# A change to a kernel

A Trainium2 kernel in Tile for eight cores. Each change is traced through the code before it is run; then its result is given, and at the end why.

## The inputs

From the reference program:

~~~python
kernel_name = 'mk_prb_d2_jaxref_r8_179cee'
~~~

The reference program's inputs, by name, type and shape, before any split over the cores:

~~~text
L0_attn_x: bfloat16 [4, 1024, 128]
L0_attn_w_kv_down: bfloat16 [128, 128]
L0_attn_w_kv_up: bfloat16 [128, 2048]
L0_attn_w_q: bfloat16 [128, 1024]
L0_attn_w_out: bfloat16 [1024, 128]
L0_ffn_w_gate: bfloat16 [352, 128]
L0_ffn_w_up: bfloat16 [352, 128]
L0_ffn_w_down: bfloat16 [128, 352]
L1_attn_wq: bfloat16 [128, 128]
L1_attn_bq: bfloat16 [128]
L1_attn_wk: bfloat16 [128, 128]
L1_attn_bk: bfloat16 [128]
L1_attn_wv: bfloat16 [128, 128]
L1_attn_bv: bfloat16 [128]
L1_attn_wo: bfloat16 [128, 128]
L1_attn_bo: bfloat16 [128]
L1_attn_rel_bias: bfloat16 [32, 16]
L1_ffn_W1: bfloat16 [512, 128]
L1_ffn_b1: bfloat16 [512]
L1_ffn_W2: bfloat16 [128, 512]
L1_ffn_b2: bfloat16 [128]
~~~

## The kernel

This version passes the check below. Parts that the changes do not touch are left out, as marked.

~~~python
import numpy as np
from concourse import bass, mybir
from concourse.libnrt import (
    PhysicalAddress,
    get_dma_mask_from_physical,
    logical_to_physical_core_id,
    TRN2_NUM_CORES_PER_NODE as NODE,
)
AF = mybir.ActivationFunctionType
ALU = mybir.AluOpType
AX = mybir.AxisListType
F32, F16, BF, U32, I32 = (mybir.dt.float32, mybir.dt.float16, mybir.dt.bfloat16, mybir.dt.uint32, mybir.dt.int32)
GROUPS = [list(range(8))]
NEG = -1.0e30
S8 = float(np.sqrt(8.0))
# ... lines 16 to 28 left out
def _phys(arm, rank):
    base = arm.logical - arm.logical % 8
    return logical_to_physical_core_id((base + rank) % NODE, arm.node_id_4, trn_type="TRN2")
# ... lines 32 to 38 left out
def _n_engines(arm, src, dst):
    return bin(get_dma_mask_from_physical(_phys(arm, src), _phys(arm, dst))).count("1")
def _buckets():
    r = np.arange(-127, 257)
    n = r
    nf = np.maximum(n, 1).astype(np.float32)
    large = 16 + (np.log(nf / np.float32(16)) / np.float32(np.log(8.0)) * np.float32(16)).astype(np.int32)
    large = np.minimum(large, 31)
    return np.maximum(np.where(n < 16, n, large), 0)
def kernel(tc, ins, outs):
    nc = tc.nc
    out = outs[0]
    mm = nc.tensor.matmul
    V, A, G = nc.vector, nc.scalar, nc.gpsimd
    import ml_dtypes
    eye = np.eye(128)
    kk, qq = np.meshgrid(np.arange(128), np.arange(128), indexing="ij")
    mT = np.where(kk > qq, NEG, 0.0)
    c_f32 = nc.inline_tensor(eye.astype(np.float32), name="c_eye32")
# ... lines 58 to 64 stand in the diff
            sel[64 * p + h, h, :] = 1.0
    c_sel = nc.inline_tensor(sel.astype(np.float16), name="c_sel")
    bk = _buckets()
    oh = (np.arange(32)[:, None] == bk[None, :]).astype(np.float32)
    oh[31, :] -= 1.0
    c_oh = nc.inline_tensor(oh.astype(ml_dtypes.bfloat16), name="c_oh")
    qL = np.zeros((5, 4, 4, 32))
    kL = np.zeros((5, 4, 4, 32))
    kL[0, :, :, 8] = 1.0
    for r in range(4):
        qL[1 + r, :, :, 9 + r] = S8
    qR = np.zeros((2, 5, 512))
    kR = np.zeros((5, 1024))
    qR[:, 0] = 1.0
# ... lines 79 to 84 left out
    c_qL = nc.inline_tensor(qL.reshape(5, 512).astype(np.float16), name="c_qL")
    c_kL = nc.inline_tensor(kL.reshape(5, 512).astype(np.float16), name="c_kL")
    c_qR = nc.inline_tensor(qR.reshape(10, 512).astype(np.float16), name="c_qR")
    c_kR = nc.inline_tensor(kR.astype(np.float16), name="c_kR")
    vm = np.zeros((128, 2), np.float32)
    for v in range(2):
        vm[(np.arange(128) // 32) % 2 == v, v] = 1.0 / S8
    c_vm = nc.inline_tensor(vm, name="c_vm")
    hf = np.zeros((2, 128, 1), np.float32)
    hf[1] = 1.0
    c_hf = nc.inline_tensor(hf.reshape(256, 1), name="c_hf")
    from contextlib import ExitStack
    with ExitStack() as es:
        cp = es.enter_context(tc.sbuf_pool(name="cp", bufs=1))
        wk2 = es.enter_context(tc.sbuf_pool(name="wk2", bufs=2))
# ... lines 100 to 130 stand in the diff
        wdn = T([128, 176], BF, "wdn")
        nc.sync.dma_start(out=wdn[:], in_=ins["L0_ffn_w_down"][:, :])
        wo0 = T([128, 4, 128], BF, "wo0")
        nc.sync.dma_start(out=wo0[:], in_=ins["L0_attn_w_out"][:, :].rearrange("(c p) n -> p c n", p=128))
        wl1raw = {}
        for nm in ("wq", "wk", "wv", "wo"):
            wl1raw[nm] = T([128, 128], BF, "l1" + nm)
            nc.sync.dma_start(out=wl1raw[nm][:], in_=ins["L1_attn_" + nm][:, :])
        rb = T([32, 16], BF, "rb")
        nc.sync.dma_start(out=rb[:], in_=ins["L1_attn_rel_bias"][:, :])
        coh = T([32, 384], BF, "coh")
        nc.sync.dma_start(out=coh[:], in_=c_oh[:, :])
        flip = T([128, 2, 128], F16, "flip")
        nc.sync.dma_start(out=flip[:].rearrange("p a b -> p (a b)"), in_=c_flip[:, :])
        hfl = T([128, 1], F32, "hfl")
        nc.sync.dma_start(out=hfl[:], in_=c_hf[bass.ds(h_s * 128, 128), :])
# ... lines 147 to 152 left out
        bqk = T([1, 2, 128], BF, "bqk")
        nc.sync.dma_start(out=qLt[:].rearrange("r a b c -> r (a b c)"), in_=c_qL[:, :])
        nc.sync.dma_start(out=kLt[:].rearrange("r a b c -> r (a b c)"), in_=c_kL[:, :])
        nc.sync.dma_start(out=qRt[:], in_=c_qR[bass.ds(h_s * 5, 5), :])
        nc.sync.dma_start(out=kRt[:], in_=c_kR[:, :])
        nc.sync.dma_start(out=bqk[:, 0, :], in_=ins["L1_attn_bq"][:].unsqueeze(0))
        nc.sync.dma_start(out=bqk[:, 1, :], in_=ins["L1_attn_bk"][:].unsqueeze(0))
        wt1 = T([128, 4, 128], BF, "w1w")
        nc.sync.dma_start(out=wt1[:], in_=ins["L1_ffn_W1"][:, :].rearrange("(c p) n -> p c n", p=128))
        wt2 = T([128, 4, 128], BF, "w2w")
        nc.sync.dma_start(out=wt2[:], in_=ins["L1_ffn_W2"][:, :].rearrange("p (c n) -> p c n", c=4))
        b1 = T([128, 4], BF, "b1")
        bvc = T([128, 1], BF, "bvc")
        bob2 = T([1, 2, 128], BF, "bob2")
        with nc.allow_non_contiguous_dma(reason="bias columns"):
            nc.sync.dma_start(out=b1[:], in_=ins["L1_ffn_b1"][:].rearrange("(c p) -> p c", p=128))
            nc.sync.dma_start(out=bvc[:], in_=ins["L1_attn_bv"][:].unsqueeze(1))
        nc.sync.dma_start(out=bob2[:, 0, :], in_=ins["L1_attn_bo"][:].unsqueeze(0))
        nc.sync.dma_start(out=bob2[:, 1, :], in_=ins["L1_ffn_b2"][:].unsqueeze(0))
        rx = T([128, 8, 128], F16, "rx")
        gat = T([128, 8, 4, 128], BF, "gat")
        V.memset(gat[:], 0.0)
        ones32 = T([128, 128], F32, "ones32")
        G.memset(ones32[:], 1.0)
        mneg = [T([128, 128], F16, f"mneg{i}") for i in range(2)]
        for i in range(2):
            G.memset(mneg[i][:], 0.0)
# ... lines 180 to 210 stand in the diff
            y = wk2.tile([P, nb, 16], F32, tag="qy", name=nm + "y")
            def scale():
                am = T([P, nb], F32, nm + "am")
                V.tensor_reduce(out=am[:], in_=x3, axis=AX.X, op=ALU.max, apply_absolute_value=True)
                V.tensor_scalar(out=sc[:], in0=am[:], scalar1=float(np.float32(1.0 / 6.0)), scalar2=1e-12, op0=ALU.mult, op1=ALU.max)
                rc = T([P, nb], F32, nm + "rc")
                V.tensor_scalar(out=rc[:], in0=sc[:], scalar1=1.0 + 2.0**-22, scalar2=None, op0=ALU.mult)
                V.reciprocal(rc[:], rc[:])
                G.tensor_tensor(out=y[:], in0=x3, in1=bc(rc[:]), op=ALU.mult)
            def round_():
# ... lines 221 to 234 stand in the diff
            ps0 = l0.enter_context(tc.psum_pool(name="ps0", bufs=2))
            pp0 = l0.enter_context(tc.sbuf_pool(name="pp0", bufs=5))
            def big(name):
                return ps0.tile([128, 1024], F32, tag="st", bufs=3, name=name)
            def small(name, dt=F32, tag="m"):
                return ps0.tile([128, 512 if dt == F32 else 1024], dt, tag=tag, bufs=1, name=name)
            xn = T([128, 8, 128], F32, "xn", "x32")
            xn16 = T([128, 8, 128], F16, "xn16", "x16")
            xnT = T([128, 1024], F16, "xnT", "xT")
            latT = T([128, 1024], F16, "latT")
            qT = T([128, 4, 1024], F16, "qT", "qT")
            kT = T([128, 4, 1024], F16, "kT", "kT")
            oT = T([128, 8, 512], F16, "oT")
# ... lines 248 to 287 stand in the diff
                V.reciprocal(rcs[:, j, 4 * par : 4 * par + 4], po[:, :, 64])
                V.tensor_tensor(out=o16s[j][:].rearrange("p a b d -> p (a b) d")[:, hs, :], in0=po[:, :, 0:64], in1=rcs[:, j, 4 * par : 4 * par + 4].unsqueeze(2).to_broadcast([128, 4, 64]), op=ALU.mult)
            o16s = {}
            def true_tile(j):
                mg = true_max(j)
                p = small("pm", F16)
                nc.tensor.transpose(p[:, 0:128], mg[:], id16[:])
                mt = wk2.tile([128, 128], F16, tag="mt", name="mt")
                V.tensor_copy(mt[:], p[:, 0:128])
                true_exp(j, mt)
            def true_banks(j, par):
                hs = [2 * c + par for c in range(4)]
                off = [(h, i) for h in hs for i in range(j)]
                return [[(h, j) for h in hs]] + [off[4 * b : 4 * b + 4] for b in range(len(off) // 4)]
            def true_max(j):
                mp = wk2.tile([128, 8, 8], F32, tag="mp", name="mp")
                for b in range(j + 1):
                    for par in range(2):
                        bl = true_banks(j, par)[b]
                        tl = big("s")
                        if b == 0:
                            mm(tl[:, 0:512], idbf, mskN.unsqueeze(1).to_broadcast([128, 4, 128]), start=True, stop=False)
                        for n, (h, i) in enumerate(bl):
                            mm(tl[:, blk(n)], qT[rows(par), h // 2, blk(j)], kT[rows(par), h // 2, blk(i)], start=(b > 0 and n == 0), stop=(n == 3))
                        t3 = tl[:, 0:512].rearrange("p (n k) -> p n k", n=4)
                        if b == 0:
                            V.tensor_reduce(out=mp[:, par::2, j], in_=t3, axis=AX.X, op=ALU.max)
                        else:
                            for n, (h, i) in enumerate(bl):
                                V.tensor_reduce(out=mp[:, h, i : i + 1], in_=tl[:, blk(n)], axis=AX.X, op=ALU.max)
                mg = mneg[j % 2]
                V.tensor_reduce(out=mg[:, 0:8], in_=mp[:, :, 0 : j + 1], axis=AX.X, op=ALU.max, negate=True)
# ... lines 320 to 349 stand in the diff
                    nc.tensor.transpose(p[:, blk(c)], o16s[j][:, c // 2, 2 * (c % 2) : 2 * (c % 2) + 2, :].rearrange("p a b -> p (a b)") , id16[:])
                V.tensor_copy(oT[:, j, :], p[:, 0:512])
            pend = []
            pos = {}
# ... lines 354 to 368 stand in the diff
                    j, c, pu = pend.pop(0)
                    if c == 0:
                        o16s[j] = wk2.tile([128, 2, 4, 64], F16, tag="o16", name="o16")
                    if c % 2 == 0:
                        pos[j] = small("po", tag="po")
                    po3 = pos[j][:, 0:260].rearrange("p (h d) -> p h d", h=4)
                    for par in range(2):
                        h = 2 * c + par
                        for i in range(j + 1):
                            mm(po3[:, 2 * (c % 2) + par, :], pu[:, par, blk(i)], v0[:, i, h, :], start=(i == 0), stop=(i == j))
                    if c % 2:
                        a = c // 2
                        normalise(j, po3, a, slice(4 * a, 4 * a + 4))
                    if c == 3:
                        late.append(j)
            late = []
            def attend(*todo):
                for j, c, *work in todo:
# ... lines 387 to 390 left out
                    if late and late[0] < j and c:
                        transpose_o(late.pop(0))
            def finish0(j):
                pf = small("pf")
                for c in range(4):
                    mm(pf[:, 0:128], oT[:, j, blk(c)], wo0[:, c, :], start=(c == 0), stop=False)
                for a in range(2):
                    mm(pf[:, 0:128], hqT[:, a, blk(j)], wdT[:, a, :], start=False, stop=(a == 1))
                V.tensor_copy(tx[:, j, :], pf[:, 0:128])
                G.tensor_tensor(out=xs[:, j, :], in0=xb[:, j, :], in1=tx[:, j, :], op=ALU.add)
# ... lines 401 to 404 left out
            q_wgu = quant(wgu[:].rearrange("p a (n s) -> p (a n) s", s=16), 88, 32, wguq[:].rearrange("p a (n s) -> p (a n) s", s=16), "qwg")
            q_wdn = quant(wdn[:].rearrange("p (n s) -> p n s", s=16), 128, 11, wdq[:].rearrange("p (n s) -> p n s", s=16), "qwd")
            def ffn_wgt():
                p = small("pwg")
                for a in range(4):
                    nc.tensor.transpose(p[:, 88 * a : 88 * a + 88], wguq[:, a, :], id32[0:88, 0:88])
                V.tensor_copy(wguT[:], p[:, 0:352])
            def ffn_wdt():
                p = small("pwd", F16)
                for a in range(2):
                    nc.tensor.transpose(p[0:88, blk(a)], wdq[:, 88 * a : 88 * a + 88], id16[:])
                V.tensor_copy(wdT[:], p[0:88, 0:256].rearrange("p (a b) -> p a b", a=2))
            hqT = T([88, 2, 1024], F16, "hqT")
            fx = {}
            def ffn_x(n):
                xq = fx["xq", n] = wk2.tile([128, 4, 128], F32, tag="xq", bufs=1, name="xq")
                fx["qx", n] = quant(xn[:, 4 * n : 4 * n + 4, :].rearrange("p a (n s) -> p (a n) s", s=16), 128, 32, xq[:].rearrange("p a (n s) -> p (a n) s", s=16), f"qx{n}")
                fx["qx", n][0]()
            def ffn_xt(n):
                xqT = fx["xqT", n] = wk2.tile([128, 512], F32, tag="xqT", bufs=1, name="xqT")
                p = small("pxq")
# ... lines 426 to 428 left out
                fx["hid", n] = wk2.tile([128, 4, 176], F32, tag="hid", bufs=1, name="hid")
            def ffn_gu(n, t):
# ... lines 431 to 435 left out
                th = wk2.tile([128, 2, 176], F32, tag="th", name="th")
# ... lines 437 to 439 left out
                V.scalar_tensor_tensor(out=hid[:, t : t + 2, :], in0=sg[:], scalar=0.5, in1=p3[:, :, 176:352], op0=ALU.mult, op1=ALU.mult)
            def ffn_h(n):
                hq = fx["hq", n] = wk2.tile([128, 4, 176], F16, tag="hq", bufs=1, name="hq")
                fx["qh", n] = quant(fx["hid", n][:].rearrange("p a (n s) -> p (a n) s", s=16), 128, 44, hq[:].rearrange("p a (n s) -> p (a n) s", s=16), f"qh{n}")
                fx["qh", n][0]()
            def ffn_ht(n, a):
                p = small("phq", F16)
                for t in range(4):
                    nc.tensor.transpose(p[0:88, blk(t)], fx["hq", n][:, t, 88 * a : 88 * a + 88], id16[:])
                V.tensor_copy(hqT[:, a, 512 * n : 512 * n + 512], p[0:88, 0:512])
            wl1 = {}
            twq = T([128, 4, 4, 32], BF, "twq")
            twk = T([128, 4, 4, 32], BF, "twk")
            G.memset(twq[:], 0.0)
            G.memset(twk[:], 0.0)
            def l1_weight(nm):
                p = small("pw" + nm, BF)
                nc.tensor.transpose(p[:, 0:128], wl1raw[nm][:], idbf)
                p4 = p[:, 0:128].rearrange("p (g i d) -> p g i d", g=4, i=4)
                if nm == "wq":
                    V.tensor_copy(twq[:, :, :, 0:8], p4)
                elif nm == "wk":
                    V.tensor_copy(twk[:, :, :, 0:8], p4)
                else:
                    wl1[nm] = T([128, 128], BF, "t" + nm)
                    V.tensor_copy(wl1[nm][:], p[:, 0:128])
            tab = T([128, 2, 16, 2, 128], F16, "tab")
            tabx = T([128, 2, 16, 128], F16, "tabx")
            def l1_tables():
                p = small("pvec")
                mm(p[0:16, 0:384], rb[:], coh[:], start=True, stop=True)
# ... lines 471 to 474 left out
                with nc.allow_non_contiguous_dma(reason="Toeplitz"):
                    for b_, x0 in ((0, 0), (1, 128)):
                        src = bass.AP(tensor=vd[:].tensor, offset=vd[:].offset + x0, ap=[[1, 128], [384, 16], [1, 128]])
                        nc.sync.dma_start(out=tab[:, 0, :, b_, :], in_=src)
                    for a in range(2):
                        nc.sync.dma_start(out=tab[64 * a : 64 * a + 64, 1], in_=tab[64 - 64 * a : 128 - 64 * a, 0])
                    for r in range(4):
                        nc.sync.dma_start(
                            out=kLt[1 + r : 2 + r, :, :, 9 + r : 10 + r].rearrange("r g i o -> r (g i) o"),
                            in_=vd[:, 0:1].unsqueeze(0),
                        )
                for a in range(2):
                    G.tensor_scalar(out=tabx[:, a], in0=tab[:, a, :, 1, :], scalar1=hfl[:, 0:1], scalar2=1.0, op0=ALU.mult, op1=ALU.mult)
                G.tensor_copy(qLt[0:1, :, :, 0:8], bqk[:, 0, :].rearrange("r (g i d) -> r g i d", g=4, i=4))
                G.tensor_copy(kLt[0:1, :, :, 0:8], bqk[:, 1, :].rearrange("r (g i d) -> r g i d", g=4, i=4))
            def ternary(w, nm):
                a = T([128, 4, 128], BF, nm + "a")
                def codes():
                    s1 = T([128, 1], F32, nm + "s1")
                    V.tensor_reduce(out=s1[:], in_=w[:].rearrange("p a b -> p (a b)"), axis=AX.X, op=ALU.add, apply_absolute_value=True)
                    p = small("pt" + nm)
                    mm(p[:, 0:1], ones32[:], s1[:], start=True, stop=True)
                    th = T([128, 2], F32, nm + "th")
# ... lines 498 to 505 stand in the diff
                        nc.tensor.transpose(p[:, blk(c)], a[:, c, :], idbf)
                    wts[nm] = T([128, 4, 128], BF, nm + "t")
                    V.tensor_scalar(out=wts[nm][:].rearrange("p a b -> p (a b)"), in0=p[:, 0:512], scalar1=-1.0, scalar2=None, op0=ALU.mult)
                return codes, turn
            tern1, tern2 = ternary(wt1, "w1"), ternary(wt2, "w2")
            wts = {}
            def l1_consts():
                b1f = wts["b1f"] = T([128, 4], F32, "b1f")
                G.tensor_copy(b1f[:], b1[:])
                p = small("pcr")
                mm(p[0:1, 0:128], bvc[:], wl1["wo"][:], start=True, stop=True)
                crow = wts["crow"] = T([1, 128], F32, "crow")
                V.tensor_tensor(out=crow[:], in0=p[0:1, 0:128], in1=bob2[:, 0, :], op=ALU.add)
                V.tensor_tensor(out=crow[:], in0=crow[:], in1=bob2[:, 1, :], op=ALU.add)
# ... lines 520 to 580 stand in the diff
                drain()
                transpose_o(7)
                finish0(7)
            w1t, w2t, b1f, crow = wts["w1"], wts["w2"], wts["b1f"], wts["crow"]
            ext = T([128, 2], F32, "ext")
            V.tensor_reduce(out=ext[:, 0:1], in_=rcs[:].rearrange("p a b -> p (a b)"), axis=AX.X, op=ALU.max)
            V.tensor_reduce(out=ext[:, 1:2], in_=rcs[:].rearrange("p a b -> p (a b)"), axis=AX.X, op=ALU.min)
            bad = T([128, 1], F32, "bad")
            V.tensor_scalar(out=bad[:], in0=ext[:, 0:1], scalar1=RC_HI, scalar2=None, op0=ALU.is_gt)
            V.scalar_tensor_tensor(out=bad[:], in0=ext[:, 1:2], scalar=RC_LO, in1=bad[:], op0=ALU.is_lt, op1=ALU.add)
            p = small("pbad")
            mm(p[0:1, 0:1], bad[:], ones32[:, 0:1], start=True, stop=True)
            nbad = T([1, 1], I32, "nbad")
            V.tensor_copy(nbad[:], p[0:1, 0:1])
            rv = nc.values_load(nbad[0:1, 0:1], min_val=0, max_val=256)
            with tc.If(rv > 0):
                for j in range(1, 8):
                    true_tile(j)
                    finish0(j)
            for arm in tc.SwitchCoreId([mybir.EngineType.Pool], n=4 * NODE):
                cc.remote_dma(rx[:], tx[:], remote_sem=cc.sems[0], **_route(arm, (arm.logical % 8) ^ 1))
# ... lines 602 to 608 stand in the diff
                return ps1.tile([128, 512 if dt == F32 else 1024], dt, tag="m", bufs=1, name=name)
            x1 = T([128, 8, 128], F32, "x1", "x32")
            xm16 = T([128, 8, 128], F16, "xm16", "x16")
            xmT = T([128, 1024], F16, "xmT", "xT")
            q1 = T([128, 2, 4, 512], F16, "q1", "qT")
            k1 = T([128, 4, 1024], F16, "k1", "kT")
# ... lines 615 to 621 stand in the diff
                    V.tensor_scalar(out=xm16[:, t, :], in0=x1[:, t, :], scalar1=mv[:, t, 0:1], scalar2=r[:, t : t + 1], op0=ALU.subtract, op1=ALU.mult)
                    A.activation(xm16[:, 4 + t, :], x1[:, 4 + t, :], AF.Identity, scale=r[:, 4 + t : 5 + t], bias=nmr[:, 4 + t : 5 + t])
                for n in range(2):
                    pt = (misc if n else big1)("pxmT", F16)
                    for t in range(4):
                        nc.tensor.transpose(pt[:, blk(t)], xm16[:, 4 * n + t, :], id16[:])
                    (A.copy if n else V.tensor_copy)(out=xmT[:, 512 * n : 512 * n + 512], in_=pt[:, 0:512])
            def proj_q(g, where=None):
                p = where or misc("pq1")
                mm(p[:, 0:512], twq[:, g].rearrange("p a b -> p (a b)"), xmT[:, 0:512], start=True, stop=False)
                mm(p[:, 0:512], qLt[:, g].rearrange("p a b -> p (a b)"), qRt[:], start=False, stop=True)
                for v in range(2):
                    A.activation(q1[:, v, g, :], p[:, 0:512], AF.Copy, scale=vmask[:, v : v + 1])
            def proj_k(g, n, where=None, eng=A):
                p = where or misc("pk1")
                s = slice(512 * n, 512 * n + 512)
                mm(p[:, 0:512], twk[:, g].rearrange("p a b -> p (a b)"), xmT[:, s], start=True, stop=False)
                mm(p[:, 0:512], kLt[:, g].rearrange("p a b -> p (a b)"), kRt[:, s], start=False, stop=True)
                (A.copy if eng is A else V.tensor_copy)(out=k1[:, g, s], in_=p[:, 0:512])
            def ffn1(c):
                p = big1("ph1")
                for d in range(2):
                    mm(p[:, 512 * d : 512 * d + 512], w1t[:, c + d, :], xmT[:, 0:512], start=True, stop=True)
                for d in range(2):
                    A.activation(g1[:, c + d, :], p[:, 512 * d : 512 * d + 512], AF.Gelu, bias=b1f[:, c + d : c + d + 1])
            def values1():
                p = big1("pv1")
                for t in range(8):
                    mm(p[:, blk(t)], xmT[:, blk(t)], wl1["wv"][:], start=(t % 4 == 0), stop=(t % 4 == 3))
                A.copy(out=v1[:, :, :, 0:8], in_=p[:].rearrange("p (t h d) -> p t h d", t=8, h=16))
            def rw(i):
                return slice(32 * i, 32 * i + 32)
            def rw2(u):
                return slice(64 * u, 64 * u + 64)
# ... lines 656 to 661 left out
            def maxes(d):
# ... lines 663 to 665 left out
                if (tt, v, n) == (0, 0, 0):
                    mps[s_] = wk2.tile([128, 2, 4, 2], F32, tag="mp1", name="mp1")
                tl = big1()
                bd = {t: "d", (t - 1) % 8: "s"}
                hit = [k for k in bd if k // 4 == n]
                def scores():
                    for u in range(2):
                        mm(tl[:, 512 * u : 512 * u + 512], q1[rw2(u), v, g, blk(t)], k1[rw2(u), g, 512 * n : 512 * n + 512], start=True, stop=(not hit))
                def band():
                    for m, k in enumerate(hit):
                        for x in range(2):
                            for u in range(2):
                                h = 4 * g + 2 * u + v
                                r = rw2(u)
                                tb = tab[r, x, h, 0, :] if bd[k] == "d" else sub(t, r, x, h)
# ... lines 681 to 695 left out
            def exps(a):
                s_, kk, v = a
                tp, g = steps[s_]
                t0 = 2 * tp
                qa = qaug[s_, v]
                tl = big1()
# ... lines 702 to 715 left out
                def band():
# ... lines 717 to 721 left out
                    pu = pp1.tile([128, 1024], BF, tag="pu1", name="pu1")
# ... lines 723 to 755 left out
            def fin1(tp, deep=False):
                o16 = o16s1.pop(tp)
# ... lines 758 to 792 left out
            with order():
# ... lines 794 to 810 left out
                fill = {0: [lambda: ffn1(0)], 1: [lambda: ffn1(2)], 3: [lambda: proj_q(1, big1("pq1"))], 5: [lambda: both_k(1)]}
# ... lines 812 to 821 left out
                put = lambda n, f, *a: slots[n].append(lambda: f(*a))
# ... lines 823 to 864 left out
~~~

## The check

Each version is built for the chip and then run in the instruction-level simulator with its race detector on. The run must end, and the outputs must be finite and agree with the reference within bounds. A version can fail by a data race, a semaphore race, a deadlock, NaN or inf, wrong values, a read of memory that it has not written, or a refusal by the build. The simulator fills memory that was never written with NaN and refuses most reads of bytes that still belong to an earlier tile. Tile gives a tile its slot at its first write; tiles of one tag take their slots in the order in which the code first writes them, while other ready work may be reordered; a deadlock over slots is found when the kernel is built.

## Change 1, to the kernel above

~~~diff
--- before.py
+++ after.py
@@ -58,7 +58,7 @@
     c_f16 = nc.inline_tensor(eye.astype(np.float16), name="c_eye16")
     fl = eye[::-1]
     c_flip = nc.inline_tensor(np.concatenate([fl, np.roll(fl, 64, 0)], 1).astype(np.float16), name="c_flip")
-    c_bf = nc.inline_tensor(np.concatenate([eye, mT, mT.T], 1).astype(ml_dtypes.bfloat16), name="c_bf")
+    c_bf = nc.inline_tensor(np.concatenate([eye, mT, mT.T, np.roll(eye, 64, 0), np.roll(mT, 64, 0)], 1).astype(ml_dtypes.bfloat16), name="c_bf")
     sel = np.zeros((128, 8, 128))
     for p in range(2):
         for h in range(8):
@@ -100,31 +100,36 @@
         dr = es.enter_context(tc.tile_pool(name="dr", bufs=1, space=bass.MemoryType.DRAM))
         def T(shape, dt, name, tag=None):
             return cp.tile(shape, dt, name=name, tag=tag or name)
-        pid_s = nc.sync.partition_id()
-        h_s = pid_s % 2
-        pid_v = nc.vector.partition_id()
-        h_v = pid_v % 2
+        wt = T([128, 512], BF, "wt")
+        G.memset(wt[:], 0.0)
+        epst = T([128, 1], F32, "epst")
+        G.memset(epst[:], 1e-5)
         xb = T([128, 8, 128], BF, "xb")
         xsrc = ins["L0_attn_x"][:, :, :].rearrange("b (t p) c -> p (b t) c", p=128)
-        nc.sync.dma_start(out=xb[:, 0:4, :], in_=xsrc[:, 0:4, :])
-        nc.scalar.dma_start(out=xb[:, 4:8, :], in_=xsrc[:, 4:8, :])
+        nc.sync.dma_start(out=xb[:, 0, :], in_=xsrc[:, 0, :])
         id16 = T([128, 128], F16, "id16")
         nc.scalar.dma_start(out=id16[:], in_=c_f16[:, :])
+        nc.sync.dma_start(out=xb[:, 1:4, :], in_=xsrc[:, 1:4, :])
         wkvd = T([128, 128], BF, "wkvd")
         nc.scalar.dma_start(out=wkvd[:], in_=ins["L0_attn_w_kv_down"][:, :])
         wq0 = T([128, 512], BF, "wq0")
         nc.scalar.dma_start(out=wq0[:], in_=ins["L0_attn_w_q"][:, :])
+        pid_s = nc.sync.partition_id()
+        h_s = pid_s % 2
         wkv = T([128, 2, 512], BF, "wkv")
         wsrc = ins["L0_attn_w_kv_up"]
         nc.sync.dma_start(out=wkv[:, 0, :], in_=wsrc[:, bass.ds(h_s * 512, 512)])
+        cbf = T([128, 5, 128], BF, "cbf")
+        nc.sync.dma_start(out=cbf[:], in_=c_bf[:, :].rearrange("p (a b) -> p a b", a=5))
+        idbf, mskT, mskN = cbf[:, 0, :], cbf[:, 1, :], cbf[:, 2, :]
+        nc.sync.dma_start(out=xb[:, 4:8, :], in_=xsrc[:, 4:8, :])
+        pid_v = nc.vector.partition_id()
+        h_v = pid_v % 2
+        id32 = T([128, 128], F32, "id32")
+        nc.sync.dma_start(out=id32[:], in_=c_f32[:, :])
         nc.sync.dma_start(out=wkv[:, 1, :], in_=wsrc[:, bass.ds(h_s * 512 + 1024, 512)])
-        cbf = T([128, 3, 128], BF, "cbf")
-        nc.sync.dma_start(out=cbf[:], in_=c_bf[:, :].rearrange("p (a b) -> p a b", a=3))
-        idbf, mskT, mskN = cbf[:, 0, :], cbf[:, 1, :], cbf[:, 2, :]
         csel = T([128, 8, 128], F16, "csel")
         nc.sync.dma_start(out=csel[:], in_=c_sel[:, :, :])
-        id32 = T([128, 128], F32, "id32")
-        nc.sync.dma_start(out=id32[:], in_=c_f32[:, :])
         wgu = T([88, 4, 128], BF, "wgu")
         nc.sync.dma_start(out=wgu[:, 0:2, :], in_=ins["L0_ffn_w_gate"][:, :].rearrange("(a p) c -> p a c", p=88))
         nc.sync.dma_start(out=wgu[:, 2:4, :], in_=ins["L0_ffn_w_up"][:, :].rearrange("(a p) c -> p a c", p=88))
@@ -180,31 +185,41 @@
         v0 = T([128, 8, 8, 65], F16, "v0")
         G.memset(v0[:, :, :, 64:65], 1.0)
         v1 = T([128, 8, 16, 32], F16, "v1")
-        V.memset(v1[:], 0.0)
-        G.memset(v1[:, :, :, 8:9], 1.0)
         mpad = [T([128, 2, 2, 4, 32], F16, f"mpad{i}") for i in range(2)]
         for i in range(2):
             G.memset(mpad[i][:], 0.0)
-        def ln_stats(src, n, nm):
+        G.memset(v1[:], 0.0)
+        G.memset(v1[:, :, :, 8:9], 1.0)
+        def ln_mv(src, n, nm):
             st = T([128, n, 6], F32, nm + "st")
             mv = T([128, n, 2], F32, nm + "mv")
             for t in range(n):
                 V.bn_stats(out=st[:, t, :], in_=src(t))
                 V.bn_aggr(out=mv[:, t, :], in_=st[:, t, :])
+            return mv
+        def ln_sqrt(mv, n, nm):
+            sd = T([128, n], F32, nm + "sd")
+            A.activation(sd[:], mv[:, :, 1], AF.Sqrt, bias=epst[:, 0:1])
+            return sd
+        def ln_rec(sd, n, nm):
+            r = T([128, n], F32, nm + "r")
+            V.reciprocal(r[:], sd[:])
+            return r
+        def ln_newton(E, mv, n, nm):
             v = T([128, n], F32, nm + "v")
-            V.tensor_scalar(out=v[:], in0=mv[:, :, 1], scalar1=1e-5, scalar2=None, op0=ALU.add)
+            E.tensor_scalar(out=v[:], in0=mv[:, :, 1], scalar1=1e-5, scalar2=None, op0=ALU.add)
             yi = T([128, n], I32, nm + "yi")
-            V.tensor_scalar(out=yi[:], in0=v[:].bitcast(I32), scalar1=1, scalar2=None, op0=ALU.arith_shift_right)
-            V.tensor_scalar(out=yi[:], in0=yi[:], scalar1=-1.0, scalar2=float(0x5F3759DF), op0=ALU.mult, op1=ALU.add)
+            E.tensor_scalar(out=yi[:], in0=v[:].bitcast(I32), scalar1=1, scalar2=None, op0=ALU.arith_shift_right)
+            E.tensor_scalar(out=yi[:], in0=yi[:], scalar1=-1.0, scalar2=float(0x5F3759DF), op0=ALU.mult, op1=ALU.add)
             cur = yi[:].bitcast(F32)
             a = T([128, n], F32, nm + "a")
             for it in range(2):
                 r = T([128, n], F32, f"{nm}r{it}")
-                V.scalar_tensor_tensor(out=a[:], in0=cur, scalar=-0.5, in1=cur, op0=ALU.mult, op1=ALU.mult)
-                V.tensor_tensor(out=a[:], in0=a[:], in1=v[:], op=ALU.mult)
-                V.scalar_tensor_tensor(out=r[:], in0=a[:], scalar=1.5, in1=cur, op0=ALU.add, op1=ALU.mult)
+                E.scalar_tensor_tensor(out=a[:], in0=cur, scalar=-0.5, in1=cur, op0=ALU.mult, op1=ALU.mult)
+                E.tensor_tensor(out=a[:], in0=a[:], in1=v[:], op=ALU.mult)
+                E.scalar_tensor_tensor(out=r[:], in0=a[:], scalar=1.5, in1=cur, op0=ALU.add, op1=ALU.mult)
                 cur = r[:]
-            return mv, r
+            return r
         def quant(x3, P, nb, out3, nm):
             bc = lambda ap: ap.unsqueeze(2).to_broadcast([P, nb, 16])
             sc = T([P, nb], F32, nm + "sc")
@@ -221,14 +236,14 @@
                 K = wk2.tile([P, nb, 16], F32, tag="qK", name=nm + "K")
                 V.tensor_scalar(out=K[:].bitcast(U32), in0=y[:].bitcast(U32), scalar1=EXPMASK, scalar2=None, op0=ALU.bitwise_and)
                 V.tensor_scalar(out=K[:], in0=K[:], scalar1=1.0, scalar2=1.5 * 2.0**22, op0=ALU.max, op1=ALU.mult)
-                V.tensor_tensor(out=y[:], in0=y[:], in1=K[:], op=ALU.add)
+                G.tensor_tensor(out=y[:], in0=y[:], in1=K[:], op=ALU.add)
                 G.tensor_tensor(out=y[:], in0=y[:], in1=K[:], op=ALU.subtract)
                 G.tensor_tensor(out=out3, in0=y[:], in1=bc(sc[:]), op=ALU.mult)
             return scale, round_
         blk = lambda i: slice(128 * i, 128 * i + 128)
         def warm(o):
             n = o.shape[-1]
-            mm(o, wq0[:, 0:128], wq0[:, 0:n], start=True, stop=True)
+            mm(o, wt[:, 0:128], wt[:, 0:n], start=True, stop=True)
         with tc.collective(replica_groups=GROUPS, shared_outs=[rx[:], gat[:]], sems=5) as cc:
             l0 = ExitStack()
             order = lambda: tc.manual_schedule(engines={mybir.EngineType.PE, mybir.EngineType.DVE, mybir.EngineType.Activation})
@@ -248,40 +263,42 @@
             tx = T([128, 8, 128], F16, "tx")
             xs = T([128, 8, 128], F32, "xs")
             rcs = T([128, 8, 8], F32, "rcs")
-            stats = {}
-            def ln0(n):
-                stats[n] = ln_stats(lambda t: xb[:, 4 * n + t, :], 4, f"ln0{n}")
-            def norm0(n):
-                mv, r = stats[n]
-                for t in range(4):
-                    V.tensor_scalar(out=xn16[:, 4 * n + t, :], in0=xb[:, 4 * n + t, :], scalar1=mv[:, t, 0:1], scalar2=r[:, t : t + 1], op0=ALU.subtract, op1=ALU.mult)
-                for t in range(4):
-                    G.tensor_scalar(out=xn[:, 4 * n + t, :], in0=xb[:, 4 * n + t, :], scalar1=mv[:, t, 0:1], scalar2=r[:, t : t + 1], op0=ALU.subtract, op1=ALU.mult)
             half = lambda n: slice(512 * n, 512 * n + 512)
-            def front_t(n):
+            toks = lambda t, n: slice(128 * t, 128 * (t + n))
+            def norm0(ts, mv, r):
+                for i, t in enumerate(ts):
+                    V.tensor_scalar(out=xn16[:, t, :], in0=xb[:, t, :], scalar1=mv[:, i, 0:1], scalar2=r[:, i : i + 1], op0=ALU.subtract, op1=ALU.mult)
+                for i, t in enumerate(ts):
+                    G.tensor_scalar(out=xn[:, t, :], in0=xb[:, t, :], scalar1=mv[:, i, 0:1], scalar2=r[:, i : i + 1], op0=ALU.subtract, op1=ALU.mult)
+            def copy(eng, out, in_):
+                (V.tensor_copy if eng is V else A.copy)(out=out, in_=in_)
+            def front_t(t0, n):
                 pt = small("pxT", F16)
-                for t in range(4):
-                    nc.tensor.transpose(pt[:, blk(t)], xn16[:, 4 * n + t, :], id16[:])
-                A.copy(out=xnT[:, half(n)], in_=pt[:, 0:512])
-            def front_l(n):
-                p = small("plat", tag="po")
-                mm(p[:], wkvd[:], xnT[:, half(n)], start=True, stop=True)
-                V.tensor_copy(latT[:, half(n)], p[:])
-            def front_q(n, c):
-                p = big("pq")
-                for d in range(2):
-                    mm(p[:, half(d)], wq0[:, blk(c + d)], xnT[:, half(n)], start=True, stop=True)
-                A.mul(qT[:, c : c + 2, half(n)], p[:].rearrange("p (c n) -> p c n", c=2), 0.125)
-            def front_k(n, c, eng):
-                p = big("pk")
-                for d in range(2):
-                    mm(p[:, half(d)], wkv[:, 0, blk(c + d)], latT[:, half(n)], start=True, stop=True)
-                (V.tensor_copy if eng is V else A.copy)(out=kT[:, c : c + 2, half(n)], in_=p[:].rearrange("p (c n) -> p c n", c=2))
+                for i in range(n):
+                    nc.tensor.transpose(pt[:, blk(i)], xn16[:, t0 + i, :], id16[:])
+                A.copy(out=xnT[:, toks(t0, n)], in_=pt[:, 0 : 128 * n])
+            def front_l(t0, n, eng):
+                p = small("plat", tag="m" if n == 4 else "po")
+                mm(p[:, 0 : 128 * n], wkvd[:], xnT[:, toks(t0, n)], start=True, stop=True)
+                copy(eng, latT[:, toks(t0, n)], p[:, 0 : 128 * n])
+            def front_qk(dst, wsb, src, t0, n, c0, eng, scale=None):
+                w = 128 if n == 1 else 512
+                m = 512 // w if n == 1 else 2
+                p = big("pqk")
+                for d in range(m):
+                    mm(p[:, w * d : w * d + 128 * n], wsb[:, blk(c0 + d)], src[:, toks(t0, n)], start=True, stop=True)
+                o, i = dst[:, c0 : c0 + m, toks(t0, n)], p[:, 0 : w * m].rearrange("p (c n) -> p c n", c=m)[:, :, 0 : 128 * n]
+                if scale:
+                    A.mul(o, i, scale)
+                else:
+                    copy(eng, o, i)
+            front_q = lambda t0, n, c0: front_qk(qT, wq0, xnT, t0, n, c0, A, 0.125)
+            front_k = lambda t0, n, c0, eng: front_qk(kT, wkv[:, 0], latT, t0, n, c0, eng)
             def front_v(t, eng):
                 p = big("pv")
                 for d in range(2):
                     mm(p[:, half(d)], latT[:, blk(t + d)], wkv[:, 1, :], start=True, stop=True)
-                (V.tensor_copy if eng is V else A.copy)(out=v0[:, t : t + 2, :, 0:64], in_=p[:].rearrange("p (t h d) -> p t h d", t=2, h=8))
+                copy(eng, v0[:, t : t + 2, :, 0:64], p[:].rearrange("p (t h d) -> p t h d", t=2, h=8))
             def rows(par):
                 return slice(64 * par, 64 * par + 64)
             def normalise(j, po, par, hs):
@@ -320,30 +337,36 @@
                 V.tensor_copy(mg[:, 64:72], mg[:, 0:8])
                 return mg
             def true_exp(j, mt):
-                o16s[j] = wk2.tile([128, 2, 4, 64], F16, tag="o16", name="o16")
                 for par in range(2):
-                    po = small("po", tag="po")
-                    po3 = po[:, 0:260].rearrange("p (h d) -> p h d", h=4)
-                    pus = {}
-                    for b in range(j + 1):
-                        bl = true_banks(j, par)[b]
-                        tl = big("st")
-                        if b == 0:
-                            mm(tl[:, 0:512], idbf, mskT.unsqueeze(1).to_broadcast([128, 4, 128]), start=True, stop=False)
-                        for n, (h, i) in enumerate(bl):
-                            mm(tl[:, blk(n)], kT[rows(par), h // 2, blk(i)], qT[rows(par), h // 2, blk(j)], start=(b > 0 and n == 0), stop=False)
-                        for n, (h, i) in enumerate(bl):
-                            mm(tl[:, blk(n)], csel[rows(par), h, :], mt[rows(par), :], start=False, stop=(n == 3))
-                        pu = wk2.tile([128, 512], BF, tag="put", bufs=8, name="put")
-                        A.activation(pu[:], tl[:, 0:512], AF.Exp)
-                        for n in range(4):
-                            pus[bl[n]] = pu[:, blk(n)]
-                    for c in range(4):
-                        h = 2 * c + par
-                        for i in range(j + 1):
-                            mm(po3[:, c, :], pus[(h, i)], v0[:, i, h, :], start=(i == 0), stop=(i == j))
-                    normalise(j, po3, par, slice(par, 8, 2))
+                    pus = true_scores(j, mt, par)
+                    true_values(j, par, pus, "po")
                 transpose_o(j)
+            def true_scores(j, mt, par):
+                pus = {}
+                for b in range(j + 1):
+                    bl = true_banks(j, par)[b]
+                    tl = big("st")
+                    if b == 0:
+                        mm(tl[:, 0:512], idbf, mskT.unsqueeze(1).to_broadcast([128, 4, 128]), start=True, stop=False)
+                    for n, (h, i) in enumerate(bl):
+                        mm(tl[:, blk(n)], kT[rows(par), h // 2, blk(i)], qT[rows(par), h // 2, blk(j)], start=(b > 0 and n == 0), stop=False)
+                    for n, (h, i) in enumerate(bl):
+                        mm(tl[:, blk(n)], csel[rows(par), h, :], mt[rows(par), :], start=False, stop=(n == 3))
+                    pu = wk2.tile([128, 512], BF, tag="put", bufs=8, name="put")
+                    A.activation(pu[:], tl[:, 0:512], AF.Exp)
+                    for n in range(4):
+                        pus[bl[n]] = pu[:, blk(n)]
+                return pus
+            def true_values(j, par, pus, tag):
+                if par == 0:
+                    o16s[j] = wk2.tile([128, 2, 4, 64], F16, tag="o16", name="o16")
+                po = small("po", tag=tag)
+                po3 = po[:, 0:260].rearrange("p (h d) -> p h d", h=4)
+                for c in range(4):
+                    h = 2 * c + par
+                    for i in range(j + 1):
+                        mm(po3[:, c, :], pus[(h, i)], v0[:, i, h, :], start=(i == 0), stop=(i == j))
+                normalise(j, po3, par, slice(par, 8, 2))
             def transpose_o(j):
                 p = small("poT", F16)
                 for c in range(4):
@@ -354,15 +377,18 @@
             def unit(j, c):
                 w = 128 * (j + 1)
                 tl = [big("st") for _ in range(2)]
-                warm(tl[0][:, 0:512])
+                if j < 5:
+                    warm(tl[0][:, 0:512])
                 for i in range(j + 1):
                     for par in range(2):
-                        mm(tl[par][:, blk(i)], kT[rows(par), c, blk(i)], qT[rows(par), c, blk(j)], start=(i % 4 == 0), stop=(i % 4 == 3 or i == j))
+                        mm(tl[par][:, blk(i)], kT[rows(par), c, blk(i)], qT[rows(par), c, blk(j)], start=(i % 4 == 0), stop=(i % 4 == 3 and i < j))
+                for x in range(2):
+                    for par in range(2):
+                        mm(tl[par][:, blk(j)], cbf[rows(par), 3 * x, :], cbf[rows(par), 3 * x + 1, :], start=False, stop=(x == 1))
                 pu = pp0.tile([128, 2, w], BF, tag="pu", name="pu")
                 for par in range(2):
                     h = 2 * c + par
                     A.activation(pu[:, par, :], tl[par][:, 0:w], AF.Exp, bias=nb[:, h : h + 1])
-                G.affine_select(out=pu[:, :, 128 * j : w], in_=pu[:, :, 128 * j : w], pattern=[[0, 2], [1, 128]], compare_op=ALU.is_ge, fill=0.0, base=0, channel_multiplier=-1)
                 pend.append((j, c, pu))
             def drain(n=0):
                 while len(pend) > n:
@@ -498,8 +524,10 @@
                     V.tensor_scalar(out=th[:, 0:1], in0=p[:, 0:1], scalar1=1.0 / 65536.0, scalar2=1e-8, op0=ALU.mult, op1=ALU.max)
                     V.tensor_scalar(out=th[:, 0:1], in0=th[:, 0:1], scalar1=0.5, scalar2=None, op0=ALU.mult)
                     V.tensor_scalar(out=th[:, 1:2], in0=th[:, 0:1], scalar1=-1.0, scalar2=None, op0=ALU.mult)
-                    V.tensor_scalar(out=a[:], in0=w[:], scalar1=th[:, 0:1], scalar2=None, op0=ALU.is_gt)
-                    V.scalar_tensor_tensor(out=a[:], in0=w[:], scalar=th[:, 1:2], in1=a[:], op0=ALU.is_lt, op1=ALU.subtract)
+                    G.tensor_scalar(out=a[:], in0=w[:], scalar1=th[:, 0:1], scalar2=None, op0=ALU.is_gt)
+                    b = wk2.tile([128, 4, 128], BF, tag="tb", name=nm + "b")
+                    G.tensor_scalar(out=b[:], in0=w[:], scalar1=th[:, 1:2], scalar2=None, op0=ALU.is_lt)
+                    G.tensor_tensor(out=a[:], in0=b[:], in1=a[:], op=ALU.subtract)
                 def turn():
                     p = small("pu" + nm, BF)
                     for c in range(4):
@@ -520,61 +548,71 @@
             nb = T([128, 8], F32, "nb")
             run = lambda f, *a: (lambda: f(*a))
             with order():
-                ln0(0)
-                norm0(0)
-                front_t(0)
-                ln0(1)
-                front_l(0)
-                front_q(0, 0)
-                front_q(0, 2)
-                norm0(1)
-                front_k(0, 0, V)
-                front_k(0, 2, A)
+                w = big("warm")
+                for n in range(14):
+                    warm(w[:, 0:512])
+                mvA = ln_mv(lambda t: xb[:, 0, :], 1, "lnA")
+                rA = ln_rec(ln_sqrt(mvA, 1, "lnA"), 1, "lnA")
+                norm0([0], mvA, rA)
+                front_t(0, 1)
+                front_l(0, 1, A)
+                mvB = ln_mv(lambda t: xb[:, 1 + t, :], 3, "lnB")
+                front_q(0, 1, 0)
+                front_k(0, 1, 0, V)
+                rB = ln_rec(ln_sqrt(mvB, 3, "lnB"), 3, "lnB")
+                norm0([1, 2, 3], mvB, rB)
                 mg0 = true_max(0)
-                front_v(0, A)
+                front_t(1, 3)
+                front_l(1, 3, A)
                 p = small("pm", F16)
                 nc.tensor.transpose(p[:, 0:128], mg0[:], id16[:])
+                cmin = T([8, 1], F32, "cmin")
+                V.tensor_reduce(out=cmin[:], in_=p[0:8, 0:128], axis=AX.X, op=ALU.min)
+                dg = T([8, 8], F32, "dg")
+                V.tensor_scalar(out=dg[:], in0=id32[0:8, 0:8], scalar1=cmin[:, 0:1], scalar2=None, op0=ALU.mult)
                 mt0 = wk2.tile([128, 128], F16, tag="mt", name="mt")
                 V.tensor_copy(mt0[:], p[:, 0:128])
-                cmin = T([8, 1], F32, "cmin")
-                V.tensor_reduce(out=cmin[:], in_=mt0[0:8, :], axis=AX.X, op=ALU.min)
-                dg = T([8, 8], F32, "dg")
-                V.tensor_scalar(out=dg[:], in0=id32[0:8, 0:8], scalar1=cmin[:, 0:1], scalar2=None, op0=ALU.mult)
-                front_t(1)
+                front_q(1, 3, 0)
                 p = small("pcb")
                 mm(p[:, 0:8], ones32[0:8, :], dg[:], start=True, stop=True)
                 V.tensor_scalar(out=nb[:], in0=p[:, 0:8], scalar1=SHIFT, scalar2=None, op0=ALU.add)
-                front_v(2, V)
-                true_exp(0, mt0)
+                front_k(1, 3, 0, V)
+                front_q(1, 3, 2)
+                front_k(1, 3, 2, V)
+                tp0 = [true_scores(0, mt0, par) for par in range(2)]
+                front_v(0, V)
+                front_v(2, A)
+                mvC = ln_mv(lambda t: xb[:, 4 + t, :], 4, "lnC")
+                rC = ln_newton(V, mvC, 4, "lnC")
                 attend(
-                    (1, 0, run(front_l, 1)),
-                    (1, 1, q_wgu[0]),
-                    (1, 2, q_wdn[0]),
-                    (1, 3, run(front_q, 1, 0), q_wgu[1]),
-                    (2, 0, run(front_q, 1, 2)),
-                    (2, 1, q_wdn[1]),
-                    (2, 2, run(front_k, 1, 0, V)),
-                    (2, 3, run(ffn_x, 0), ffn_wgt),
-                    (3, 0, run(front_k, 1, 2, V)),
-                    (3, 1, lambda: fx["qx", 0][1](), ffn_wdt),
-                    (3, 2, run(front_v, 4, V)),
-                    (3, 3, run(front_v, 6, A)),
-                    (4, 0, run(ffn_xt, 0), l1_tables),
-                    (4, 1, run(ffn_gu, 0, 0)),
-                    (4, 2, run(ffn_gu, 0, 2)),
-                    (4, 3, run(ffn_h, 0)),
-                    (5, 0, run(l1_weight, "wq"), lambda: fx["qh", 0][1]()),
-                    (5, 1, run(ffn_x, 1), run(l1_weight, "wk")),
-                    (5, 2, lambda: fx["qx", 1][1](), run(ffn_ht, 0, 0)),
-                    (5, 3, run(ffn_ht, 0, 1), run(l1_weight, "wv")),
-                    (6, 0, run(ffn_xt, 1)),
-                    (6, 1, run(ffn_gu, 1, 0), run(finish0, 0)),
-                    (6, 2, run(ffn_gu, 1, 2), run(finish0, 1)),
-                    (6, 3, run(ffn_h, 1), run(finish0, 2)),
-                    (7, 0, lambda: fx["qh", 1][1](), run(l1_weight, "wo"), tern1[0]),
-                    (7, 1, tern1[1], run(finish0, 3), tern2[0]),
-                    (7, 2, run(ffn_ht, 1, 0), tern2[1]),
-                    (7, 3, run(ffn_ht, 1, 1), l1_consts, run(finish0, 4)),
+                    (1, 0, run(true_values, 0, 0, tp0[0], "po"), run(true_values, 0, 1, tp0[1], "m"), lambda: late.append(0)),
+                    (1, 1, run(norm0, [4, 5, 6, 7], mvC, rC)),
+                    (1, 2, run(front_t, 4, 4), q_wgu[0]),
+                    (1, 3, run(front_l, 4, 4, A)),
+                    (2, 0, run(front_q, 4, 4, 0), q_wgu[1]),
+                    (2, 1, run(front_k, 4, 4, 0, V)),
+                    (2, 2, run(front_q, 4, 4, 2), q_wdn[0]),
+                    (2, 3, run(front_k, 4, 4, 2, V)),
+                    (3, 0, run(ffn_x, 0), ffn_wgt),
+                    (3, 1, run(front_v, 4, A), q_wdn[1]),
+                    (3, 2, lambda: fx["qx", 0][1]()),
+                    (3, 3, run(front_v, 6, V)),
+                    (4, 0, run(ffn_x, 1), ffn_wdt),
+                    (4, 1, run(ffn_xt, 0)),
+                    (4, 2, run(ffn_gu, 0, 0)),
+                    (4, 3, run(ffn_gu, 0, 2), l1_tables),
+                    (5, 0, run(ffn_h, 0), lambda: fx["qx", 1][1]()),
+                    (5, 1, run(l1_weight, "wq"), tern1[0]),
+                    (5, 2, run(l1_weight, "wk"), lambda: fx["qh", 0][1]()),
+                    (5, 3, run(ffn_xt, 1)),
+                    (6, 0, run(ffn_gu, 1, 0)),
+                    (6, 1, run(ffn_gu, 1, 2)),
+                    (6, 2, run(ffn_h, 1), run(ffn_ht, 0, 0)),
+                    (6, 3, run(ffn_ht, 0, 1), tern1[1]),
+                    (7, 0, lambda: fx["qh", 1][1](), run(l1_weight, "wv"), tern2[0], run(finish0, 0)),
+                    (7, 1, run(l1_weight, "wo"), run(finish0, 1), run(finish0, 2)),
+                    (7, 2, tern2[1], l1_consts, run(finish0, 3)),
+                    (7, 3, run(ffn_ht, 1, 0), run(ffn_ht, 1, 1), run(finish0, 4)),
                 )
                 finish0(5)
                 finish0(6)
@@ -602,7 +640,7 @@
             cc.wait_inc(cc.sems[0], 16, acquire=[rx[:]])
             l0.close()
             ps1 = es.enter_context(tc.psum_pool(name="ps1", bufs=1, reuse_waits="tile"))
-            pp1 = es.enter_context(tc.sbuf_pool(name="pp1", bufs=13))
+            pp1 = es.enter_context(tc.sbuf_pool(name="pp1", bufs=11))
             def big1(name="d", dt=F32):
                 return ps1.tile([128, 1024 if dt == F32 else 2048], dt, tag="d", bufs=3, name=name)
             def misc(name, dt=F32):
@@ -615,7 +653,8 @@
             g1 = T([128, 4, 512], BF, "g1")
             qaug = {}
             def ln1():
-                mv, r = ln_stats(lambda t: x1[:, t, :], 8, "ln1")
+                mv = ln_mv(lambda t: x1[:, t, :], 8, "ln1")
+                r = ln_rec(ln_sqrt(mv, 8, "ln1"), 8, "ln1")
                 nmr = T([128, 8], F32, "nmr")
                 V.scalar_tensor_tensor(out=nmr[:], in0=mv[:, :, 0], scalar=-1.0, in1=r[:], op0=ALU.mult, op1=ALU.mult)
                 for t in range(4):
~~~

### Trace

1. Hunks in order.
   - `c_bf` grows to 5×128 columns.
   - The loads are reordered; `wt` and `epst` are added, and `cbf` grows to [128,5,128].
   - The `v1` memset moves to Pool.
   - `ln_stats` splits into `ln_mv`, `ln_sqrt`, `ln_rec` and `ln_newton`.
   - One add in quant moves to Pool, and `warm` reads `wt`.
   - The front functions take a token range. `true_exp` splits into `true_scores` and `true_values`.
   - `unit` masks by matmul in place of `affine_select`.
   - `ternary` compares on Pool with tag "tb".
   - The schedule is rewritten.
   - `pp1` goes from 13 to 11 bufs, and `ln1` uses Sqrt.

2. Loads. `h_s` is now defined just before `wkv[:, 0, :]`, its first printed use; `hfl` and `qRt` come later. `xb` is filled by tokens 0, 1:4 and 4:8, which is all eight. `c_bf` has 5·128 = 640 columns and is viewed with `a=5`. Indices 0, 1, 2 keep their meaning; 3 and 4 are eye and mT rolled by 64 rows. `wt` and `epst` are memset on Pool before their readers in the code, so the dependency is tracked.

3. Is the mask in `unit` complete with only 64 contraction rows? For par=0, x=0 the product of `cbf[0:64, 0]` and `cbf[0:64, 1]` gives rows 0–63 of mT and zero elsewhere. For x=1, rows 0–63 of the rolled arrays are original rows 64–127, so the product gives the other half. The sum is mT. For par=1 the halves swap. mT is NEG where k > q, and the scores are laid out with k on partitions, so this matches the removed select, which kept q − k ≥ 0. Exp of about −1e30 is 0, with no infinity on the way.

4. Accumulation flags. With j=1: i=0 starts, i=1 has start False and writes columns whose bits the i=0 start left clear, so it overwrites; the two masks then add to blk(1), and stop falls on x=1. With j=4: i=3 stops bank 0, i=4 starts bank 1 with stop False, and the masks land in blk(4). With j=7: i=7 has `i < j` False, so the group stays open for the masks. With j=3, i=3 likewise stays open. The Trainium skill states that a write without `first_mm` adds where the bit is set and overwrites elsewhere; this fits. Do row tiles clash? Scores and masks of `tl[par]` all use rows(par), and the two par values have separate tiles and so separate banks.

5. `front_qk`. For n=1: w=128, m=4, c0=0, so four 128-column products fill p[:, 0:512] and reach `dst[:, 0:4, 0:128]`. For n=3: w=512, m=2, columns 0:384 and 512:896 are written, and the view `[:, :, 0:384]` reads exactly those. For n=4 the full banks are used. `wkv[:, 0]` is a 2-D AP and `blk` slices it. Chunk 1:4 has c0=0 and 2; chunk 4:8 likewise at (2,0) to (2,3). All of qT and kT is written before unit(4,0) reads block 4.

6. Values. `front_v(0)` and `front_v(2)` precede attend and fill v0 blocks 0–3. Blocks 4–7 come at (3,1) and (3,3), before j=4. `front_v` reads latT 4:8, written at (1,3).

7. Statistics. `mvB` has three entries and `norm0([1,2,3])` indexes i = 0..2. `ln_newton(V, ...)` runs only on Vector, so no two-op tensor form reaches Pool. Sqrt takes a [128,1] fp32 bias and the output `sd` is fully written before `reciprocal`. ScalarE owns Sqrt, and its table error is small beside the fp16 rounding of `xn16` and `xm16`.

8. PSUM tag "po" has one slot. Can `true_values(0,0,...,"po")` at (1,0) collide with an open `pos[1]`? The order of work and drain inside attend is in left-out lines. Before the change `front_l(1)` also took tag "po" from the same work position (1,0), and it too needed the slot free at that point. So that placement is settled by the old list. par 1 uses "m", and its normalise ends before the next "m" tile. `front_l` with n=4 takes "m" at (1,3), avoiding the then open `pos`.

9. Tag "m" before attend: "pm" is read by `cmin` and `mt0`, then "pcb" is written. Each tile's last reader precedes the next writer in code, so in-order PE, DVE and Activation do not wait on something behind themselves. `cmin` reads fp16 PSUM, which Vector may do at any dtype.

10. `o16`: o16[0] is created in `true_values` par 0. `late.append(0)` follows, and at (1,1), c=1 pops it to `transpose_o(0)`. `late` is assigned before attend runs. Both halves of `rcs[:, 0]` are written. `finish0(0)` at (7,0) finds oT written. "o16" with 2 slots has at most j and j+1 live.

11. wk2 slots. The "qy" tiles live as wgu (1,2)–(2,0), wdn (2,2)–(3,1), qx0 (3,0)–(3,2), qx1 (4,0)–(5,0), qh0 (5,0)–(5,2), qh1 (6,2)–(7,0): never more than two. "xq": xq0 is last read at (4,1), xq1 first written at (5,0). "xqT": the first is used by the gu calls to (4,3), the second is written at (5,3). "hid": hid0 is consumed by `ffn_h(0)` at (5,0), hid1 written at (6,0). "hq": hq0 is last read at (6,3), hq1 written by the round at (7,0). These orders hold.

12. Readers of new positions. `finish0(0..3)` needs hqT half 0, written at (6,2) and (6,3). `finish0(4)` follows both `ffn_ht(1, ·)` in the same entry. wdT is made at (4,0), after `q_wdn[1]` at (3,1). `wl1["wo"]` at (7,1) precedes `l1_consts` at (7,2). tern1 codes at (5,1) precede the turn at (6,3); tern2 at (7,0) precedes (7,2).

13. `ternary` on Pool: `b - a` equals the former (w < −th) − (w > th). All operands are in SBUF (w, th, a, b). The quant add moved to Pool also has y and K in SBUF. Pool never touches PSUM here.

14. Space. Gains: wt 1024, cbf 512, tb 2·1024 = 2048 bytes. In the late phase pp1 returns 2·2048 = 4096, and several small statistics tiles go. In the early phase pp0 is 5·4096 = 20480, against 13·2048 = 26624 for the old pp1, so 6144 of slack covers 3584.

15. Do 11 "pu1" slots suffice in layer 1? The distance between exps and their consumers lies in left-out lines, so the printed code does not decide it. With PE and Activation in fixed order, too few slots would be found as a deadlock at build.

16. The printed faults all close. The riskiest new access is the masked accumulation in `unit`, closed by `stop=(i % 4 == 3 and i < j)` with the rolled halves; the residue is the pp1 depth. The forecast is a pass.

Verdict before the run: it passes the check (chance of passing: 83 in 100).

### Result

The version passed the check.

## Why change 1 passed

A near version deadlocked:

~~~text
concourse.bass_interp.DeadlockException: Deadlock detected!
Tile plat_517 (needed by I-518, InstMatmult from kernel.py::282) is waiting for a slot of tag 'po' of pool 'ps0' (bufs=1); all of that tag's slots are held by po_512.
If the tiles on a line above must be live at the same time, raise bufs= for their tag or give some of them another tag.
Core 0, ins I-519, InstTensorCopy from kernel.py::274 deadlocked waiting for instruction I-518, InstMatmult from kernel.py::282 to complete in instruction I-519
Core 0, ins I-522, InstMatmult from kernel.py::246 deadlocked waiting for instruction I-518, InstMatmult from kernel.py::282 to start in instruction I-522
[cut]
~~~

From that version to this one:

~~~diff
--- before.py
+++ after.py
@@ -279,5 +279,5 @@
                 A.copy(out=xnT[:, toks(t0, n)], in_=pt[:, 0 : 128 * n])
             def front_l(t0, n, eng):
-                p = small("plat", tag="po")
+                p = small("plat", tag="m" if n == 4 else "po")
                 mm(p[:, 0 : 128 * n], wkvd[:], xnT[:, toks(t0, n)], start=True, stop=True)
                 copy(eng, latT[:, toks(t0, n)], p[:, 0 : 128 * n])
~~~

The easiest place to break was the single-slot tag `po`, which the last `front_l` would share with an open accumulator. Work handed to `attend` runs while `pend` still holds units. When `drain` reaches an even c, `pos[j] = small("po", tag="po")` takes the only slot. It keeps that slot until `normalise(j, po3, a, ...)` has run for the following odd c.

In this version `run(front_l, 4, 4, A)` sits at (1, 3), inside such a pair. The line `tag="m" if n == 4 else "po"` sends it to the other single-slot tag, whose tiles are each read out before the next is written. The two earlier calls, with n of 1 and 3, still take `po`, but they run before `attend`, when no `pos[j]` exists.

The near version had `tag="po"` for every call. Its message says `plat_517` waits for a slot of `po` with bufs=1 while `po_512` holds it. The code names a tile `po` only in `drain` and in `true_values`, and `true_values` normalises its tile before it returns, so `po_512` is the even-c accumulator of an open pair: its odd-c matmuls and `normalise` come later in the PE and Vector order that `order()` fixes, behind the waiting matmul. The rule, tiles of a tag served in code order from bufs slots, comes from the message and the stated Tile behaviour. No program was built, so nothing reaches a chip.

The trace in hindsight. The forecast was right. Step 8 named the tag, and its "avoiding the then open `pos`" is the near version's fault; step 9 covers tag `m` only before `attend`. Step 8 also rested on left-out lines of `attend` and on the old list's (1, 0).

Step 10's "at (1,1), c=1 pops it" holds: `late.append(0)` runs in the work of (1, 0), where c is 0, so the test `late[0] < j and c` first passes at (1, 1), whatever its place in that entry. Step 14's sums recount: 1024 + 512 + 2048 = 3584, and 26624 − 20480 = 6144.

The pass settles step 15's doubt: 11 `pu1` slots build without a deadlock. It also settles that `true_values(0, 0, ..., "po")` at (1, 0) finds the slot free.

To carry over. When a helper that takes a one-slot PSUM tag is moved into a list of work interleaved with a fixed-order pipeline, check whether an accumulator of that tag is still open at the new position, with its closing instructions later on the same engine.
